# A change to a kernel

A Trainium2 kernel in raw Bass. Each change is traced through the code before it is run; then its result is given, and at the end why.

## The inputs

From the reference program:

~~~python
kernel_name = 'mk_adaln_ffn_d2_seqx_r4_50f7b5'
~~~

The reference program's inputs, by name, type and shape:

~~~text
x: float32 [64, 64, 1024]
cond_512: float32 [64, 128]
L0_cond_weights: float32 [4, 64, 64, 3]
L0_cond_biases: float32 [4, 64]
L0_cond_mod_w: float32 [4, 64, 128]
L0_cond_mod_b: float32 [4, 64]
L0_ffn_identity: float32 [1024, 1024]
L1_cond_weights: float32 [4, 64, 64, 3]
L1_cond_biases: float32 [4, 64]
L1_cond_mod_w: float32 [4, 64, 128]
L1_cond_mod_b: float32 [4, 64]
L1_ffn_W_base: float32 [1024, 1024]
L1_ffn_b_base: float32 [1024]
L1_ffn_lora_A: float32 [16, 8, 1024]
L1_ffn_lora_B: float32 [16, 1024, 8]
L1_ffn_router_W: float32 [16, 1024]
L1_ffn_router_b: float32 [16]
L1_ffn_domain_prior: float32 [16]
L1_ffn_active: int32 [4]
~~~

## The kernel

This version passes the check below. Parts that the changes do not touch are left out, as marked.

~~~python
from contextlib import ExitStack
import concourse.bass as bass
import numpy as np
from concourse import mybir
ALU = mybir.AluOpType
ACT = mybir.ActivationFunctionType
F32 = mybir.dt.float32
F32R = mybir.dt.float32r
I32 = mybir.dt.int32
AX_X = mybir.AxisListType.X
NB, C, L = 64, 64, 1024
P = 128
NPAIR = NB // 2
# ... lines 14 to 16 left out
PAD = 2
NSH = 2 * PAD + 1
MINI = 8
MH = MINI // 2
CHUNKS = L // P
# ... lines 22 to 24 left out
E_TOT, E_ACT, R = 16, 4, 8
ZR = E_ACT * R
NZ = ZR + E_ACT
# ... lines 28 to 35 left out
def ffn_outs(pairs):
    return 2 * pairs + 2
def stores(pairs):
    return 16 * pairs + 16
def build(nc, a):
    with ExitStack() as ctx:
# ... lines 42 to 45 left out
        bank = [ctx.enter_context(nc.psum_tensor(f"bank{i}", [P, 512], F32)) for i in range(8)]
        comp_ps, conv_ps, ffn_ps, lora_ps = bank[0:2], bank[2:4], bank[4:6], bank[6]
# ... lines 48 to 50 left out
        ident = sb("ident", [P, P])
# ... lines 52 to 70 left out
        tst_h, tst_l = sb("tst_h", [P, 5, P], F32R), sb("tst_l", [P, 5, P], F32R)
        dmv_h, dmv_l = sb("dmv_h", [P, 4, P], F32R), sb("dmv_l", [P, 4, P], F32R)
        ends = sb("ends", [P, NPAIR, 2, MINI])
# ... lines 74 to 83 left out
        f_in = [sb(f"f_in{i}", [P, L]) for i in range(2)]
        fw_h = sb("fw_h", [P, CHUNKS, L], F32R)
        fw_l = sb("fw_l", [P, CHUNKS, L], F32R)
        xraw = sb("xraw", [P, 2, L])
        xres = sb("xres", [P, L])
        xout = sb("xout", [P, L])
# ... lines 90 to 95 left out
        tw = [sb(f"tw{h}", [P, 2, NSH, 2, C], F32R) for h in range(2)]
# ... lines 97 to 102 left out
        ct_h = sb("ct_h", [P, CHUNKS, 2, C], F32R)
        ct_l = sb("ct_l", [P, CHUNKS, 2, C], F32R)
# ... lines 105 to 119 left out
        ar = sb("ar", [P, CHUNKS, 2 * NZ], F32R)
        fold = sb("fold", [2 * NZ, NZ])
        z_sum = sb("z_sum", [2 * NZ, P])
# ... lines 123 to 128 stand in the diff
        gate = sb("gate", [P, 16])
        za = sb("za", [P, ZR])
        zcat = sb("zcat", [P, P])
        zt = sb("zt", [P, P], F32R)
        layers = [
            dict(x=a["x"], out=x1, w=a["L0_cond_weights"], b=a["L0_cond_biases"],
                            mw=a["L0_cond_mod_w"], mb=a["L0_cond_mod_b"], f=a["L0_ffn_identity"], lora=False),
# ... lines 136 to 142 stand in the diff
                 "t_ready blur_ready mst_ready split_hi split_ready t_lo conv_acc c_mid c_edge ct_acc ct_hi ct_ready ffn_acc ffn_out stored").split()
        for n, ly in enumerate(layers):
            ly["s"] = {k: sem(f"{k}_{n}") for k in names}
# ... lines 146 to 148 left out
        zs = {k: sem(k) for k in (
            "style_acc pack_ready lora_in ident_made iota_made bias_row_moved ln_in ln_ready sel_ready bt_acc bt_ready ar_acc "
            "lora_late ar_ready bb_acc bb_ready z_acc logit_ready exp_ready zcat_ready zt_acc zt_ready zeroed sta_zero fold_made z_out fold_acc").split()}
        block = ctx.enter_context(nc.Block())
        @block.sync
        def _(sp):
            def load_params(ly):
                s = ly["s"]
                for g in range(2):
                    sp.dma_start(w_in[half(g)], ly["w"].rearrange("l o i k -> o l i k")).then_inc(s["params"], 16)
                    sp.dma_start(mw_in[half(g)], ly["mw"].rearrange("l c s -> c l s")).then_inc(s["params"], 16)
                    sp.dma_start(modb[half(g)], ly["mb"].rearrange("l c -> c l"), allow_slow_non_contiguous=True).then_inc(s["params"], 16)
                    sp.dma_start(bias[half(g)], ly["b"].rearrange("l c -> c l"), allow_slow_non_contiguous=True).then_inc(s["params"], 16)
            def load_lora():
                for dst, src in ((act_i[:, :], a["L1_ffn_active"].unsqueeze(0).broadcast_to([P, E_ACT])),
                                 (a_in, a["L1_ffn_lora_A"].rearrange("e r h -> (e r) h")),
                                 (b_in, a["L1_ffn_lora_B"].rearrange("e (p g) r -> p e g r", g=CHUNKS)),
                                 (rb_in[:, :], a["L1_ffn_router_b"].unsqueeze(1)),
# ... lines 167 to 174 stand in the diff
                sp.dma_start(xraw[half(1), :, 0:L - 1], x_pair[j, :, :, 1:L]).then_inc(ly["s"]["x_load"], 16)
            def rows(t):
                return t.rearrange("(j h) c l -> j (h c) l", h=2)
            def load_res(ly, j):
                sp.dma_start(xres[:, :], rows(ly["x"])[j]).then_inc(ly["s"]["res_load"], 16)
            def store(ly, j):
                sp.dma_start(rows(ly["out"])[j], xout[:, :]).then_inc(ly["s"]["stored"], 16)
            first, second = layers
            sp.dma_start(style_in, a["cond_512"]).then_inc(first["s"]["params"], 16)
            load_params(first)
            for n, ly in enumerate(layers):
                s = ly["s"]
                sp.sem_inc(s["stored"], 16)
                if n:
                    sp.wait_ge(first["s"]["stored"], stores(NPAIR))
# ... lines 190 to 210 stand in the diff
                    load_x(ly, j)
                    sp.wait_ge(s["ffn_out"], ffn_outs(j - 1))
                    store(ly, j - 2)
                    load_res(ly, j - 1)
                sp.wait_ge(s["ffn_out"], ffn_outs(NPAIR - 1))
                store(ly, NPAIR - 2)
                load_res(ly, NPAIR - 1)
                if not n:
                    sp.wait_ge(s["x_ready"], 2 * NPAIR)
                    sp.wait_ge(s["stored"], stores(1))
                    load_x(second, 0)
                    sp.wait_ge(zs["bb_ready"], 1)
                    sp.dma_start(bb[97:98, :].bitcast(F32), b_part[96:97, :]).then_inc(zs["bias_row_moved"], 16)
                    for ec in range(2):
# ... lines 225 to 230 stand in the diff
            nc.gpsimd.memset(ident[:, :], 0.0).then_inc(zs["ident_made"], 1)
            pool.wait_ge(zs["ident_made"], 1)
            nc.gpsimd.affine_select(out=ident[:, :], in_=ident[:, :], compare_op=ALU.not_equal, fill=1.0, base=0,
# ... lines 234 to 243 left out
            for g in range(2):
                pool.wait_ge(zs["fold_made"], g + 1)
                nc.gpsimd.affine_select(out=fold[:, :], in_=fold[:, :], compare_op=ALU.not_equal, fill=1.0, base=-NZ * g,
                                        pattern=[[-1, NZ]], channel_multiplier=1).then_inc(zs["fold_made"], 1)
            for ly in layers:
# ... lines 249 to 259 left out
                def body(j, first=False):
                    split_low(j, 0)
                    split_low(j, 1)
                    if first:
                        pool.wait_ge(s["edge_ready"], 1)
                        if ly is not layers[0]:
                            pool.wait_ge(layers[0]["s"]["ct_acc"], 2 * NPAIR)
# ... lines 267 to 278 left out
        def _(act):
# ... lines 280 to 283 left out
            def prep_sqrt(ly):
                act.wait_ge(ly["s"]["dvar_ready"], 1)
                nc.scalar.activation(dsq, dvar[:, :, :], ACT.Sqrt).then_inc(ly["s"]["dsqrt"], 1)
# ... lines 287 to 305 left out
            def prep_late_loads(ly):
                act.wait_ge(ly["s"]["w2_ready"], 2)
                act.wait_ge(ly["s"]["modt_acc"], 1)
# ... lines 309 to 321 left out
            for n, ly in enumerate(layers):
# ... lines 323 to 328 left out
                def fw_high(g0, g1):
                    for g in range(g0, g1):
                        act.wait_ge(s["fw_acc"], g + 1)
                        dst = fw_h[:, 4 * (g % 2):4 * (g % 2) + 4, (g // 2) * P:(g // 2 + 1) * P]
                        nc.scalar.copy(dst, bank[6 + g % 2][:, :].rearrange("p (k e) -> p k e", k=4)).then_inc(s["fw_hi"], 1)
# ... lines 334 to 336 left out
                def x_high(j, first=False):
                    act.wait_ge(s["x_load"], 32 * j + 32)
                    if not first:
# ... lines 340 to 343 left out
                def compose_high(j, first=False, lora=False):
                    for h in range(2):
# ... lines 346 to 352 stand in the diff
                        nc.scalar.copy(z_sum[:, :], lora_ps[0:2 * NZ, 0:P]).then_inc(zs["z_out"], 1)
                    act.wait_ge(s["q_acc"], j + 1)
# ... lines 355 to 361 stand in the diff
                    for h in range(2):
                        w3_high(j + 1, h)
# ... lines 364 to 375 stand in the diff
                                             bias=beta[:, bass.ds(2 * j + h, 1)]).then_inc(s["c_mid"], 1)
                        if not h and step is not None:
                            prep(step)
                    if first:
                        fw_high(4, 2 * CHUNKS)
                    for part, ks in enumerate((slice(0, 6), slice(6, 8))):
                        if part and not first:
                            act.wait_ge(s["ffn_acc"], 2 * j)
                        for h in range(2):
                            if part:
                                act.wait_ge(s["ct_ready"], 4 * j + h + 1)
                            else:
                                act.wait_ge(s["ct_acc"], 2 * j + h + 1)
                            nc.scalar.copy(ct_h[:, ks, h, :],
# ... lines 390 to 393 left out
                def zt_out(j):
                    act.wait_ge(zs["zt_acc"], j + 1)
                    nc.scalar.copy(zt[0:98, :], lora_ps[0:98, 256:256 + P]).then_inc(zs["zt_ready"], 1)
# ... lines 397 to 412 left out
                if ly["lora"]:
                    act.wait_ge(zs["z_acc"], NPAIR)
                    nc.scalar.copy(z_sum[:, :], lora_ps[0:2 * NZ, 0:P]).then_inc(zs["z_out"], 1)
# ... lines 416 to 418 left out
        def _(dve):
# ... lines 420 to 422 left out
            def linker(n):
                def link(ins):
                    steps_done[n] += 1
                    ins.then_inc(layers[n]["s"]["chain"], 1)
                    dve.wait_ge(layers[n]["s"]["chain"], steps_done[n])
                return link
            def prep_squares(ly, link):
                s = ly["s"]
                dve.wait_ge(s["params"], 16 * (8 if ly["lora"] else 9))
                link(v.tensor_tensor(wsq[:, :, :, :], w_in[:, :, :, :], w_in[:, :, :, :], ALU.mult))
                v.tensor_reduce(wsum[:, :, :].rearrange("p l i -> p (l i)"),
                                wsq[:, :, :, :].rearrange("p l i k -> p (l i) k"), AX_X, ALU.add).then_inc(s["w2_ready"], 1)
# ... lines 435 to 437 left out
                last.then_inc(s["w2_ready"], 1)
            def prep_turned(ly, link):
# ... lines 440 to 443 left out
                dve.wait_ge(s["modt_acc"], 1)
                v.tensor_copy(mw_t, bank[6][:, :].rearrange("p (l c) -> p l c", l=NL)).then_inc(s["modt"], 1)
                dve.wait_ge(s["w2_acc"], 1)
                v.tensor_copy(wsum_t[:, :, :], bank[7][0:C, :].rearrange("p (l o) -> p l o", l=NL)).then_inc(s["modt"], 1)
            def prep_styles(ly, link):
                s, s_all = ly["s"], ly["s_all"]
                dve.wait_ge(s["s_acc"], 1)
                link(v.tensor_tensor(s_all[:, :, :], bank[6][:, 0:NL * NB].rearrange("p (l b) -> p l b", l=NL),
                                     modb[:, :].unsqueeze(2).broadcast_to([P, NL, NB]), ALU.add))
                v.tensor_tensor(ssq[:, :, :], s_all[:, :, :], s_all[:, :, :], ALU.mult).then_inc(s["s_ready"], 1)
            def prep_scales(ly, link):
                s = ly["s"]
                s_all, lam1, lam2, lam3, lam4, beta = (ly[k] for k in SCALES)
                dve.wait_ge(s["d_acc"], 1)
                v.tensor_scalar(dvar[:, :, :], bank[6][:, 0:NL * NB].rearrange("p (l b) -> p l b", l=NL),
                                SCALE * SCALE, EPS, ALU.mult, ALU.add).then_inc(s["dvar_ready"], 1)
                dve.wait_ge(s["dsqrt"], 1)
# ... lines 461 to 473 left out
            def prep_stationaries(ly, link):
# ... lines 475 to 493 left out
                if ly["lora"]:
                    dve.wait_ge(layers[0]["s"]["split_ready"], 3)
# ... lines 496 to 510 left out
            def prep_bias(ly, link, i):
                s = ly["s"]
                dve.wait_ge(s["bias_acc"], i + 1)
                lam, add, dst = ((ly["lam2"][:, :], add2[:, :], bc[0]), (ly["lam3"][:, 0:NB], add3[:, :], bc[1]),
                                 (ly["lam4"][:, :], bias[:, 3:4].broadcast_to([P, NB]), ly["beta"]))[i]
                link(v.tensor_tensor(bc[2][:, :], bank[6][:, 0:NB], lam, ALU.mult))
                v.tensor_tensor(dst[:, :], bc[2][:, :], add, ALU.add).then_inc(s["bias_ready"], 1)
# ... lines 518 to 550 left out
            def prep_b_rows(link):
                dve.wait_ge(zs["bb_acc"], 1)
                for g in range(2):
                    cols = slice(512 * g, 512 * g + 512)
# ... lines 555 to 559 left out
                v.tensor_tensor(b_part[96:97, :], bias_in, bb[96:97, :].bitcast(F32), ALU.subtract).then_inc(zs["bb_ready"], 1)
            def prep(i):
# ... lines 562 to 573 left out
                elif i == 5:
                    prep_bias(ly, link, 0)
                    prep_b_turned(0)
                    prep_bias(ly, link, 1)
                    prep_b_turned(1)
                    prep_prior(link)
                elif i == 6:
# ... lines 581 to 586 stand in the diff
                link = linker(n)
                dve.sem_inc(s["ffn_out"], 2)
                if n == 0:
                    for t in (pst[:, :, :, :], layers[0]["lam3"][:, :], layers[1]["lam3"][:, :], zcat[:, :]):
                        link(v.memset(t, 0.0))
                    v.memset(zcat[:, 96:98], 1.0)
                    for h in range(2):
                        v.memset(tw[h][half(0), :, 0, 1, :].bitcast(F32), 0.0)
                    link(v.memset(bb[:, :].bitcast(F32), 0.0))
                    prep_squares(ly, link)
                    prep_turned(ly, link)
                    prep_styles(ly, link)
# ... lines 599 to 605 stand in the diff
                        at = (slice(None), slice(4 * (g % 2), 4 * (g % 2) + 4), slice((g // 2) * P, (g // 2 + 1) * P))
                        v.tensor_tensor(fw_l[at], bank[6 + g % 2][:, :].rearrange("p (k e) -> p k e", k=4), fw_h[at].bitcast(F32),
                                        ALU.subtract).then_inc(s["fw_ready"], 1)
                def scaled(dst, ps, lam, add, shape, tmp):
                    link(v.tensor_tensor(tmp, ps, lam.broadcast_to(shape), ALU.mult))
                    return v.tensor_tensor(dst, tmp, add.broadcast_to(shape), ALU.add)
                tm = mtmp[:, :]
                def ends_0():
                    if ly["lora"]:
                        dve.wait_ge(zs["bias_row_moved"], 16)
                    for t in (x8, y8):
                        last = v.memset(t[:, :, :, 0::MH + 1], 0.0)
                    link(last)
                    dve.wait_ge(s["ends"], 32)
                    for p in range(2):
                        for h in range(2):
                            last = v.tensor_tensor(
                                x8[half(p), :, h::2, 1:1 + MH].rearrange("p e b m -> p b e m"), ends[half(h), :, :, p::2],
                                s_all[half(h), 0, h::2].unsqueeze(2).unsqueeze(3).broadcast_to([C, NPAIR, 2, MH]), ALU.mult)
                    last.then_inc(s["x8_ready"], 1)
                def ends_1():
                    dve.wait_ge(s["m1_acc"], 1)
                    for e in range(2):
                        last = scaled(y8[:, e, :, 1:1 + MH], bank[4][:, e * 256:e * 256 + 256].rearrange("p (b m) -> p b m", m=MH),
                                      lam1[:, :].unsqueeze(2), add1[:, :].unsqueeze(2), [P, NB, MH],
                                      tm[:, e * 256:e * 256 + 256].rearrange("p (b m) -> p b m", m=MH))
                    last.then_inc(s["y8_ready"], 1)
                    link(v.memset(z16[:, :, :, 0::2 * MH + 1], 0.0))
                def ends_2():
                    dve.wait_ge(s["m2_acc"], 1)
                    for q in range(2):
                        for e in range(2):
                            link(scaled(z16[:, e, :, 1 + q:1 + 2 * MH:2],
                                        bank[q][:, e * 256:e * 256 + 256].rearrange("p (b m) -> p b m", m=MH),
                                        lam2[:, :].unsqueeze(2), add2[:, :].unsqueeze(2), [P, NB, MH],
                                        tm[:, e * 256:e * 256 + 256].rearrange("p (b m) -> p b m", m=MH)))
                    v.tensor_tensor(z16[half(0), 0, :, 1], z16[half(0), 0, :, 1], add2q[half(0), :], ALU.subtract)
                    v.tensor_tensor(z16[half(1), 1, :, 2 * MH], z16[half(1), 1, :, 2 * MH], add2q[half(1), :],
                                    ALU.subtract).then_inc(s["z16_ready"], 1)
                    link(v.memset(u16[:, :, :, 0::2 * MH + 1], 0.0))
# ... lines 646 to 654 left out
                def ends_4():
# ... lines 656 to 659 left out
                    v.tensor_scalar(edge[:, :, :, :].rearrange("p b g m -> p (b g m)"), tm[:, 0:256], bias[:, 3:4], None,
                                    ALU.add).then_inc(s["edge_ready"], 1)
                def low(dst, ps, lam, high):
                    return stt(out=dst, in0=ps, scalar=lam, in1=high.bitcast(F32), op0=ALU.mult, op1=ALU.subtract)
                def w3_low(j, h):
                    dve.wait_ge(s["w3_hi"], 2 * j + h + 1)
                    low(w3_l[h][:, :], pst[:, :, :, :].rearrange("p a q c -> p (a q c)"), lam3[:, bass.ds(2 * j + h, 1)],
                        w3_h[h][:, :]).then_inc(s["w3_ready"], 1)
                def compose_low(j, lora=False, first=False):
                    for h in range(2):
                        dve.wait_ge(s["p_hi"], 2 * j + h + 1)
                        low(p_l[:, h, :, :].rearrange("p a c -> p (a c)"), comp_ps[h][:, 0:5 * C], lam2[:, bass.ds(2 * j + h, 1)],
# ... lines 672 to 707 stand in the diff
                        dve.wait_ge(s["ct_hi"], 4 * j + 2 * part + h + 1)
                        v.tensor_tensor(ct_l[:, ks, h, :], conv_ps[h][:, :].rearrange("p (k o) -> p k o", o=C)[:, ks, :],
                                        ct_h[:, ks, h, :].bitcast(F32), ALU.subtract).then_inc(s["ct_ready"], 1)
                GSTEPS = 7
                def gates(j):
# ... lines 713 to 716 left out
                    glink(v.tensor_tensor(gate[:, 0:4], lora_ps[:, P + ZR:P + NZ], const4[:, :], ALU.add), 1)
# ... lines 718 to 720 left out
                    glink(v.tensor_reduce(gate[:, 13:14], gate[:, 8:12], AX_X, ALU.add), 3)
                    glink(v.reciprocal(gate[:, 14:15], gate[:, 13:14]), 4)
                    glink(v.tensor_scalar(gate[:, 0:4], gate[:, 8:12], gate[:, 14:15], LORA_SCALE, ALU.mult, ALU.mult), 5)
                    glink(v.tensor_tensor(za[:, :].rearrange("p (e r) -> p e r", r=R),
                                          lora_ps[:, P:P + ZR].rearrange("p (e r) -> p e r", r=R),
                                          gate[:, 0:4].unsqueeze(2).broadcast_to([P, E_ACT, R]), ALU.mult), 6)
                    v.tensor_copy(zcat[:, 2 * ZR:3 * ZR].bitcast(F32R), za[:, :])
                    glink(v.tensor_copy(zcat[:, 0:ZR].bitcast(F32R), za[:, :]), 7)
                    v.tensor_tensor(zcat[:, ZR:2 * ZR], za[:, :], zcat[:, 0:ZR], ALU.subtract).then_inc(zs["zcat_ready"], 1)
# ... lines 730 to 742 stand in the diff
                    compose_low(j, ly["lora"])
# ... lines 744 to 751 stand in the diff
                        body(j)
                    for step in range(PREPS):
                        body(PREP + step, step)
                with dve.Fori(1 if n else PREP + PREPS, NPAIR) as j:
# ... lines 756 to 765 stand in the diff
            def three(out, wh, wl, xh, xl, start, stop):
                mm(out, wh, xh, start=start, stop=False, skip_group_check=True)
                mm(out, wh, xl, start=False, stop=False, skip_group_check=True)
                return mm(out, wl, xh, start=False, stop=stop, skip_group_check=True)
            flat = lambda t: t.rearrange("p q c -> p (q c)")
            def prep_mod(ly):
                s = ly["s"]
                pe.wait_ge(s["params"], 16 * (8 if ly["lora"] else 9))
                for l in range(NL):
                    last = nc.tensor.transpose(bank[6][:, l * P:(l + 1) * P], mw_in[:, l, :], ident[:, :])
                last.then_inc(s["modt_acc"], 1)
                pe.wait_ge(s["w2_ready"], 1)
                for l in range(NL):
                    last = mm(bank[7][0:C, l * P:(l + 1) * P], wsum[:, l, :], ident[:, :], start=True, stop=True)
                last.then_inc(s["w2_acc"], 1)
# ... lines 781 to 787 left out
            def prep_styles(ly):
                s = ly["s"]
                pe.wait_ge(s["modt"], 2)
                for l in range(NL):
                    last = mm(bank[6][:, l * NB:(l + 1) * NB], mw_t[:, l, :], style_t[:, :], start=True, stop=True)
                last.then_inc(s["s_acc"], 1)
                pe.wait_ge(s["w2_ready"], 2)
                prep_wt(ly, 0)
            def prep_demod(ly):
                s = ly["s"]
                pe.wait_ge(s["s_ready"], 1)
                for l in range(NL):
                    last = mm(bank[6][:, l * NB:(l + 1) * NB], wsum_t[:, l, :], ssq[half(0), l, :], start=True, stop=True)
                last.then_inc(s["d_acc"], 1)
                pe.wait_ge(s["wt_ready"], 1)
                prep_wt(ly, 1)
            def prep_bias(ly, i):
                s = ly["s"]
                if i:
                    pe.wait_ge(s["bias_ready"], i)
                else:
                    pe.wait_ge(s["mst_ready"], 1)
                steps = (((1, 3), m2, add1), (range(3), m3, bc[0]), (range(4), m4, bc[1]))[i]
                for k in steps[0]:
                    last = mm(bank[6][:, 0:NB], flat(steps[1][:, k, :, :]), steps[2][:, :], start=(k == steps[0][0]),
                              stop=(k == steps[0][-1]))
                last.then_inc(s["bias_acc"], 1)
# ... lines 815 to 841 left out
            def prep_between(i):
                if i == 1:
                    prep_styles(layers[1])
                elif i == 5:
                    prep_bias(layers[1], 1)
# ... lines 847 to 849 left out
            def prep_after(i):
                if i == 0:
                    prep_mod(layers[1])
                elif i == 1:
                    prep_demod(layers[1])
                elif i == 4:
                    prep_bias(layers[1], 0)
                    prep_b_turn(0)
# ... lines 858 to 863 stand in the diff
                    pe.wait_ge(zs["ident_made"], 2)
                    pe.wait_ge(s["params"], 16 * 9)
                    nc.tensor.transpose(bank[5][:, 0:NB], style_in, ident[0:NB, 0:NB]).then_inc(zs["style_acc"], 1)
# ... lines 867 to 877 stand in the diff
                            pe.wait_ge(s["bias_ready"], 3)
                            if ly["lora"]:
                                pe.wait_ge(zs["bb_ready"], 1)
# ... lines 881 to 887 stand in the diff
                    pe.wait_ge(s["mst_ready"], 1)
                    if n:
                        pe.wait_ge(layers[0]["s"]["ffn_out"], ffn_outs(NPAIR))
                    for sh in range(3):
                        last = mm(bank[4][:, :], flat(m1[:, sh, :, :]), x8[:, :, :, sh:sh + MH].rearrange("p e b m -> p (e b) m"),
                                  start=(sh == 0), stop=(sh == 2))
                    last.then_inc(s["m1_acc"], 1)
                def ends_2():
                    pe.wait_ge(s["y8_ready"], 1)
                    pe.wait_ge(s["t_ready"], 2)
                    for i, (q, sh) in enumerate(((1, 1), (0, 0), (1, 0), (0, -1))):
                        last = mm(bank[q][:, :], flat(m2[:, i, :, :]),
                                  y8[:, :, :, 1 + sh:1 + sh + MH].rearrange("p e b m -> p (e b) m"),
                                  start=(i < 2), stop=(i >= 2))
                    last.then_inc(s["m2_acc"], 1)
# ... lines 903 to 918 left out
                def stage_p(j):
                    for h in range(2):
                        pe.wait_ge(s["w3_ready"], 2 * j + h + 1)
                        for g in range(2):
                            last = three(comp_ps[h][:, g * C:(g + 4) * C], w3_h[h][:, g * P:(g + 1) * P],
                                         w3_l[h][:, g * P:(g + 1) * P], flat2(dmv_h, g), flat2(dmv_l, g), g == 0, g == 1)
                        last.then_inc(s["p_acc"], 1)
                def stage_q(j):
                    pe.wait_ge(s["p_ready"], 2 * j + 2)
                    out = comp_ps[0][:, :].rearrange("p (h r c) -> p h r c", h=2, c=C)
                    for i, (t, rs) in enumerate(Q_STEPS):
                        a0, cnt = 2 * rs[0] - t + 2, len(rs)
                        src = slice(a0, a0 + 2 * cnt - 1, 2)
                        last = three(out[:, :, rs[0] + 2:rs[0] + 2 + cnt, :], qst_h[:, 1 - t, :], qst_l[:, 1 - t, :],
# ... lines 933 to 944 stand in the diff
                    pe.wait_ge(s["t_ready"], 2 * j + h + 1)
                    pe.wait_ge(s["x_ready"], 2 * j + h + 1)
                    if not first:
                        pe.wait_ge(s["ct_ready"], 4 * j)
                    for u in range(NSH):
                        last = three(conv_ps[h][:, :], flat(tw[h][:, 0, u, :, :]), flat(tw[h][:, 1, u, :, :]),
                                     x_h[h][:, u:u + HL], x_l[h][:, u:u + HL], u == 0, u == NSH - 1)
                    last.then_inc(s["conv_acc"], 1)
                def stage_turn(j):
                    for h in range(2):
                        pe.wait_ge(s["c_mid"], 2 * j + h + 1)
                        pe.wait_ge(s["c_edge"], 2 * j + h + 1)
# ... lines 957 to 979 stand in the diff
                        mm(lora_ps[:, P:P + NZ], z_sum[:, :], fold[:, :], start=True, stop=True).then_inc(zs["fold_acc"], 1)
                def turn_z(j):
# ... lines 982 to 1043 stand in the diff
                    with pe.Fori(1, PREP) as j:
                        body(j)
                    for step in range(PREPS):
# ... lines 1047 to 1058 stand in the diff
def kernel(**inputs):
    import concourse.bacc as _bacc
    from concourse import mybir as _mybir
# ... lines 1062 to 1072 left out
~~~

## The check

Each version is built for the chip and then run in the instruction-level simulator with its race detector on. The run must end, and the outputs must be finite and agree with the reference within bounds. A version can fail by a data race, a semaphore race, a deadlock, NaN or inf, wrong values, a read of memory that it has not written, or a refusal by the build. The simulator fills memory that was never written with NaN and refuses most reads of bytes that still belong to an earlier tile.

## Change 1, to the kernel above

~~~diff
--- before.py
+++ after.py
@@ -123,6 +123,7 @@
         bb = sb("bb", [P, L], F32R)
         b_part = win[1][:, 0:L]
         b_pack = b_part.rearrange("p (g e r) -> p g e r", g=CHUNKS, e=E_TOT)
+        f_rows = [f_in[0], f_in[1], xres, xout]
         a_in, r_in, bias_in = f_in[0][:, :], win[0][0:E_TOT, 0:L], win[0][96:97, 0:L]
         b_in = f_in[1][:, :].rearrange("p (e g r) -> p e g r", e=E_TOT, g=CHUNKS)
         b_t = f_in[1]
@@ -136,7 +137,7 @@
             dict(x=x1, out=a["out"], w=a["L1_cond_weights"], b=a["L1_cond_biases"],
                             mw=a["L1_cond_mod_w"], mb=a["L1_cond_mod_b"], f=a["L1_ffn_W_base"], lora=True),
         ]
-        names = ("params ends f_load0 f_load1 modt_acc modt s_acc s_ready w2_acc w2_ready d_acc dvar_ready dsqrt "
+        names = ("params ends f_load0 f_load1 f_load2 f_load3 modt_acc modt s_acc s_ready w2_acc w2_ready d_acc dvar_ready dsqrt "
                  "wt_acc wt_ready x8_ready m1_acc y8_ready m2_acc z16_ready m3_acc u16_ready "
                  "m4_acc edge_ready bias_acc bias_ready fw_acc fw_hi fw_ready chain "
                  "x_load res_load x_hi x_ready w3_hi w3_ready p_acc p_hi p_ready q_acc q_hi q_ready t_acc t_hi "
@@ -167,8 +168,7 @@
                                  (pr_in[:, :], a["L1_ffn_domain_prior"].unsqueeze(1))):
                     sp.dma_start(dst, src).then_inc(zs["lora_in"], 16)
             def load_f(ly, ec):
-                sp.dma_start(f_in[ec % 2][:, :], ly["f"][ec * P:(ec + 1) * P, :]
-                             ).then_inc((ly["s"]["f_load0"], ly["s"]["f_load1"])[ec % 2], 16)
+                sp.dma_start(f_rows[ec % 4][:, :], ly["f"][ec * P:(ec + 1) * P, :]).then_inc(ly["s"][f"f_load{ec % 4}"], 16)
             def load_x(ly, j):
                 x_pair = ly["x"].rearrange("(j h) c l -> j c h l", h=2)
                 sp.dma_start(xraw[half(0)], x_pair[j]).then_inc(ly["s"]["x_load"], 16)
@@ -190,21 +190,21 @@
                 for e in range(2):
                     sp.dma_start(ends[:, :, e, :], rows(ly["x"])[:, :, e * (L - MINI):e * (L - MINI) + MINI]
                                  .rearrange("j r l -> r j l")).then_inc(s["ends"], 16)
+                for ec in ((3,) if n else range(4)):
+                    load_f(ly, ec)
                 if not n:
-                    for ec in range(2):
-                        load_f(ly, ec)
                     load_x(ly, 0)
-                for ec in range(2, CHUNKS):
-                    sp.wait_ge(s["fw_acc"], 2 * (ec - 1))
+                for ec in range(4, CHUNKS):
+                    sp.wait_ge(s["fw_acc"], 2 * (ec - 3))
                     load_f(ly, ec)
-                    if ec == 3:
+                    if ec == 4:
                         sp.wait_ge(s["x_ready"], 2)
                         load_x(ly, 1)
-                        load_res(ly, 0)
+                sp.wait_ge(s["fw_acc"], 2 * CHUNKS)
+                load_res(ly, 0)
                 if not n:
                     sp.wait_ge(s["edge_ready"], 1)
                     load_params(second)
-                    sp.wait_ge(s["fw_acc"], 2 * CHUNKS)
                     load_lora()
                 with sp.Fori(2, NPAIR) as j:
                     sp.wait_ge(s["x_ready"], 2 * j)
@@ -225,6 +225,8 @@
                         load_f(second, ec)
                 sp.wait_ge(s["ffn_out"], ffn_outs(NPAIR))
                 store(ly, NPAIR - 1)
+                if not n:
+                    load_f(second, 2)
             sp.wait_ge(s["stored"], stores(NPAIR))
         @block.gpsimd
         def _(pool):
@@ -346,7 +348,7 @@
                         act.wait_ge(s["p_acc"], 2 * j + h + 1)
                         nc.scalar.activation(p_h[:, h, :, :].rearrange("p a c -> p (a c)"), comp_ps[h][:, 0:5 * C], ACT.Copy,
                                              scale=lam2[:, bass.ds(2 * j + h, 1)]).then_inc(s["p_hi"], 1)
-                    if first:
+                    if first and n == 0:
                         fw_high(0, 2)
                     if lora:
                         act.wait_ge(zs["z_acc"], j)
@@ -355,7 +357,7 @@
                     for h in range(2):
                         nc.scalar.activation(q_h[:, h, :], comp_ps[0][:, 4 * C * h:4 * C * (h + 1)], ACT.Copy,
                                              scale=lam1[:, bass.ds(2 * j + h, 1)]).then_inc(s["q_hi"], 1)
-                    if first:
+                    if first and n == 0:
                         fw_high(2, 4)
                     if lora:
                         gate_exp(j - 1)
@@ -364,12 +366,14 @@
                     x_high(j, first)
                     for h in range(2):
                         act.wait_ge(s["t_acc"], 2 * j + h + 1)
-                        nc.scalar.activation(tw[h][:, 0, :, 0, :], comp_ps[h][:, 0:NSH * C].rearrange("p (u c) -> p u c", c=C),
+                        nc.scalar.activation(tw[h][:, 0, :, 0, :], comp_ps[1 - h][:, 0:NSH * C].rearrange("p (u c) -> p u c", c=C),
                                              ACT.Copy, scale=s_all[:, 0, bass.ds(2 * j + h, 1)]).then_inc(s["t_hi"], 1)
                     if lora:
                         zt_out(j - 1)
                 def conv_out(j, first=False, step=None):
                     for h in range(2):
+                        if first and n and h:
+                            fw_high(0, 4)
                         act.wait_ge(s["conv_acc"], 2 * j + h + 1)
                         nc.scalar.activation(conv[h][:, 2:HL - 2], conv_ps[h][:, 2:HL - 2], ACT.Identity,
                                              scale=lam4[:, bass.ds(2 * j + h, 1)],
@@ -581,6 +585,14 @@
                     prep_bias(ly, link, 2)
                     prep_rows(link)
                     prep_b_rows(link)
+            def ffn_result(ly, j, e):
+                s = ly["s"]
+                dve.wait_ge(s["ffn_acc"], 2 * j + e + 1)
+                if not e:
+                    dve.wait_ge(s["res_load"], 16 * j + 16)
+                    dve.wait_ge(s["stored"], stores(j))
+                v.tensor_tensor(xout[:, 512 * e:512 * e + 512], ffn_ps[e][:, :], xres[:, 512 * e:512 * e + 512],
+                                ALU.add).then_inc(s["ffn_out"], 1)
             for n, ly in enumerate(layers):
                 s = ly["s"]
                 s_all, lam1, lam2, lam3, lam4, beta = (ly[k] for k in SCALES)
@@ -599,7 +611,6 @@
                     prep_scales(ly, link)
                     prep_stationaries(ly, link)
                     prep_split(ly, link)
-                    prep_bias(ly, link, 0)
                 def fw_low(g0, g1):
                     for g in range(g0, g1):
                         dve.wait_ge(s["fw_hi"], g + 1)
@@ -672,36 +683,29 @@
                             p_h[:, h, :, :].rearrange("p a c -> p (a c)")).then_inc(s["p_ready"], 1)
                     if first:
                         if ly is layers[0]:
-                            for i in (1, 2):
+                            for i in range(3):
                                 prep_bias(ly, link, i)
-                        fw_low(0, 2)
+                            fw_low(0, 2)
                     dve.wait_ge(s["q_hi"], 2 * j + 2)
                     for h in range(2):
                         low(q_l[:, h, :], comp_ps[0][:, 4 * C * h:4 * C * (h + 1)], lam1[:, bass.ds(2 * j + h, 1)],
                             q_h[:, h, :]).then_inc(s["q_ready"], 1)
-                    if first:
+                    if first and n == 0:
                         fw_low(2, 4)
                     if lora:
                         gates(j - 1)
                     for h in range(2):
                         w3_low(j + 1, h)
-                    if first:
+                    if first and n == 0:
                         ends_0()
                     for h in range(2):
                         dve.wait_ge(s["t_hi"], 2 * j + h + 1)
-                        low(tw[h][:, 1, :, 0, :], comp_ps[h][:, 0:NSH * C].rearrange("p (u c) -> p u c", c=C),
+                        low(tw[h][:, 1, :, 0, :], comp_ps[1 - h][:, 0:NSH * C].rearrange("p (u c) -> p u c", c=C),
                             s_all[:, 0, bass.ds(2 * j + h, 1)], tw[h][:, 0, :, 0, :]).then_inc(s["t_lo"], 1)
                         dve.wait_ge(s["t_lo"], 2 * j + h + 1)
                         v.tensor_copy(tw[h][half(1), :, :, 1, :], tw[h][half(0), :, :, 0, :].bitcast(F32))
                         v.tensor_copy(tw[h][half(0), :, 1:NSH, 1, :], tw[h][half(1), :, 0:NSH - 1, 0, :].bitcast(F32)
                                       ).then_inc(s["t_ready"], 1)
-                def ffn_result(j, e):
-                    dve.wait_ge(s["ffn_acc"], 2 * j + e + 1)
-                    if not e:
-                        dve.wait_ge(s["res_load"], 16 * j + 16)
-                        dve.wait_ge(s["stored"], stores(j))
-                    v.tensor_tensor(xout[:, 512 * e:512 * e + 512], ffn_ps[e][:, :], xres[:, 512 * e:512 * e + 512],
-                                    ALU.add).then_inc(s["ffn_out"], 1)
                 def turned_low(j, part):
                     ks = (slice(0, 6), slice(6, 8))[part]
                     for h in range(2):
@@ -730,13 +734,23 @@
                 for h in range(2):
                     w3_low(0, h)
                 compose_low(0, first=True)
-                ends_1()
-                ends_2()
-                fw_low(4, 8)
+                if n:
+                    for e in range(2):
+                        ffn_result(layers[0], NPAIR - 1, e)
+                    fw_low(0, 8)
+                    ends_0()
+                    ends_1()
+                    fw_low(8, 10)
+                    ends_2()
+                    fw_low(10, 12)
+                else:
+                    ends_1()
+                    ends_2()
+                    fw_low(4, 10)
                 ends_3()
-                fw_low(8, 12)
+                fw_low(10 + 2 * n, 14)
                 ends_4()
-                fw_low(12, 16)
+                fw_low(14, 16)
                 for part in range(2):
                     turned_low(0, part)
                 def body(j, step=None):
@@ -744,8 +758,8 @@
                     if step is not None:
                         prep(step)
                     turned_low(j, 0)
-                    ffn_result(j - 1, 0)
-                    ffn_result(j - 1, 1)
+                    ffn_result(ly, j - 1, 0)
+                    ffn_result(ly, j - 1, 1)
                     turned_low(j, 1)
                 if n == 0:
                     with dve.Fori(1, PREP) as j:
@@ -756,10 +770,10 @@
                     body(j)
                 if n == 0:
                     prep_split(layers[1], linker(1))
-                if ly["lora"]:
+                if n:
                     gates(NPAIR - 1)
-                for e in range(2):
-                    ffn_result(NPAIR - 1, e)
+                    for e in range(2):
+                        ffn_result(ly, NPAIR - 1, e)
         @block.tensor
         def _(pe):
             mm = nc.tensor.matmul
@@ -858,6 +872,36 @@
                 elif i == 5:
                     prep_bias(layers[1], 2)
                     prep_rows()
+            ctf = lambda t, k: t[:, k, :, :].rearrange("p h o -> p (h o)")
+            def ffn_chunk(ly, j, k, es=(0, 1)):
+                for e in es:
+                    cols = slice(512 * e, 512 * e + 512)
+                    last = three(ffn_ps[e][:, :], ctf(ct_h, k), ctf(ct_l, k), fw_h[:, k, cols], fw_l[:, k, cols],
+                                 k == 0, k == CHUNKS - 1 and not ly["lora"])
+                return last
+            def ffn_begin(ly, j):
+                s = ly["s"]
+                pe.wait_ge(s["ct_ready"], 4 * j + 2)
+                if ly["lora"]:
+                    pe.wait_ge(s["ct_ready"], 4 * j + 4)
+                    for k in range(CHUNKS):
+                        for part in (ct_h, ct_l):
+                            last = mm(lora_ps[0:2 * NZ, 0:P], ar[:, k, :], ctf(part, k), start=(k == 0 and part is ct_h),
+                                      stop=(k == CHUNKS - 1 and part is ct_l), skip_group_check=True)
+                    last.then_inc(zs["z_acc"], 1)
+                pe.wait_ge(s["ffn_out"], ffn_outs(j))
+            def ffn_end(ly, j):
+                s = ly["s"]
+                pe.wait_ge(s["ct_ready"], 4 * j + 4)
+                for e in range(2):
+                    for k in (CHUNKS - 2, CHUNKS - 1):
+                        last = ffn_chunk(ly, j, k, (e,))
+                    if ly["lora"]:
+                        if not e:
+                            pe.wait_ge(zs["zt_ready"], j + 1)
+                        last = mm(ffn_ps[e][:, :], zt[0:98, :], bb[0:98, 512 * e:512 * e + 512], start=False, stop=True,
+                                  skip_group_check=True)
+                    last.then_inc(s["ffn_acc"], 1)
             for n, ly in enumerate(layers):
                 s = ly["s"]
                 if n == 0:
@@ -867,11 +911,10 @@
                     prep_mod(ly)
                     prep_styles(ly)
                     prep_demod(ly)
-                    prep_bias(ly, 0)
                 def turn_weights(g0, g1):
                     for g in range(g0, g1):
                         ec = g // 2
-                        pe.wait_ge((s["f_load0"], s["f_load1"])[ec % 2], 16 * (ec // 2 + 1))
+                        pe.wait_ge(s[f"f_load{ec % 4}"], 16 * (ec // 4 + 1))
                         if g >= 2:
                             pe.wait_ge(s["fw_ready"], g - 1)
                         elif g == 0:
@@ -881,7 +924,7 @@
                         for k in range(4):
                             ck = 4 * (g % 2) + k
                             last = nc.tensor.transpose(bank[6 + g % 2][:, k * P:(k + 1) * P],
-                                                       f_in[ec % 2][:, 256 * (ck // 2) + ck % 2:256 * (ck // 2) + 256:2], ident[:, :])
+                                                       f_rows[ec % 4][:, 256 * (ck // 2) + ck % 2:256 * (ck // 2) + 256:2], ident[:, :])
                         last.then_inc(s["fw_acc"], 1)
                 def ends_1():
                     pe.wait_ge(s["x8_ready"], 1)
@@ -933,12 +976,12 @@
                                      p_h[:, :, src, :], p_l[:, :, src, :], i == 0, i == 3)
                     last.then_inc(s["q_acc"], 1)
                 def stage_t(j):
-                    pe.wait_ge(s["q_ready"], 2 * j + 2)
-                    for h in range(2):
+                    for h in range(2):
+                        pe.wait_ge(s["q_ready"], 2 * j + h + 1)
                         for i, (d, rs) in enumerate(T_STEPS):
                             u0, cnt = (d + 2 * rs[0]) // 2 + 2, len(rs)
                             src = slice((rs[0] + 2) * C, (rs[0] + 2 + cnt) * C)
-                            last = three(comp_ps[h][:, u0 * C:(u0 + cnt) * C], tst_h[:, d + 2, :], tst_l[:, d + 2, :],
+                            last = three(comp_ps[1 - h][:, u0 * C:(u0 + cnt) * C], tst_h[:, d + 2, :], tst_l[:, d + 2, :],
                                          q_h[:, h, src], q_l[:, h, src], i == 0, i == len(T_STEPS) - 1)
                         last.then_inc(s["t_acc"], 1)
                 def stage_conv(j, h, first=False):
@@ -957,23 +1000,6 @@
                         for k in range(HL // P):
                             last = nc.tensor.transpose(conv_ps[h][:, k * P:(k + 1) * P], conv[h][:, k * P:(k + 1) * P], ident[:, :])
                         last.then_inc(s["ct_acc"], 1)
-                ctf = lambda t, k: t[:, k, :, :].rearrange("p h o -> p (h o)")
-                def ffn_chunk(j, k, es=(0, 1)):
-                    for e in es:
-                        cols = slice(512 * e, 512 * e + 512)
-                        last = three(ffn_ps[e][:, :], ctf(ct_h, k), ctf(ct_l, k), fw_h[:, k, cols], fw_l[:, k, cols],
-                                     k == 0, k == CHUNKS - 1 and not ly["lora"])
-                    return last
-                def ffn_begin(j):
-                    pe.wait_ge(s["ct_ready"], 4 * j + 2)
-                    if ly["lora"]:
-                        pe.wait_ge(s["ct_ready"], 4 * j + 4)
-                        for k in range(CHUNKS):
-                            for part in (ct_h, ct_l):
-                                last = mm(lora_ps[0:2 * NZ, 0:P], ar[:, k, :], ctf(part, k), start=(k == 0 and part is ct_h),
-                                          stop=(k == CHUNKS - 1 and part is ct_l), skip_group_check=True)
-                        last.then_inc(zs["z_acc"], 1)
-                    pe.wait_ge(s["ffn_out"], ffn_outs(j))
                 def fold_z(j):
                     if ly["lora"]:
                         pe.wait_ge(zs["z_out"], j + 1)
@@ -982,62 +1008,76 @@
                     if ly["lora"]:
                         pe.wait_ge(zs["zcat_ready"], j + 1)
                         nc.tensor.transpose(lora_ps[:, 256:256 + P], zcat[:, :], ident[:, :]).then_inc(zs["zt_acc"], 1)
-                def ffn_end(j):
-                    pe.wait_ge(s["ct_ready"], 4 * j + 4)
-                    for e in range(2):
-                        for k in (CHUNKS - 2, CHUNKS - 1):
-                            last = ffn_chunk(j, k, (e,))
-                        if ly["lora"]:
-                            if not e:
-                                pe.wait_ge(zs["zt_ready"], j + 1)
-                            last = mm(ffn_ps[e][:, :], zt[0:98, :], bb[0:98, 512 * e:512 * e + 512], start=False, stop=True,
-                                      skip_group_check=True)
-                        last.then_inc(s["ffn_acc"], 1)
                 if ly["lora"]:
                     pe.wait_ge(zs["bias_row_moved"], 16)
                     pe.wait_ge(zs["fold_made"], 3)
                 pe.wait_ge(s["split_ready"], 1)
+                if n:
+                    ffn_begin(layers[0], NPAIR - 1)
+                    ffn_chunk(layers[0], NPAIR - 1, 0)
                 stage_p(0)
-                if n == 0:
-                    for i in (1, 2):
+                if n:
+                    ffn_chunk(layers[0], NPAIR - 1, 1)
+                else:
+                    for i in range(3):
                         prep_bias(ly, i)
-                turn_weights(0, 2)
+                    turn_weights(0, 2)
                 pe.wait_ge(s["split_ready"], 2)
                 stage_q(0)
-                turn_weights(2, 4)
+                if n:
+                    for k in (2, 3):
+                        ffn_chunk(layers[0], NPAIR - 1, k)
+                else:
+                    turn_weights(2, 4)
                 pe.wait_ge(s["split_ready"], 3)
                 stage_t(0)
-                ends_1()
-                stage_conv(0, 0, True)
+                if n:
+                    for k in (4, 5):
+                        ffn_chunk(layers[0], NPAIR - 1, k)
+                    ffn_end(layers[0], NPAIR - 1)
+                    stage_conv(0, 0, True)
+                    turn_weights(0, 4)
+                    stage_conv(0, 1, True)
+                    turn_weights(4, 8)
+                    ends_1()
+                    turn_weights(8, 10)
+                else:
+                    ends_1()
+                    stage_conv(0, 0, True)
                 ends_2()
-                stage_conv(0, 1, True)
-                turn_weights(4, 8)
+                if not n:
+                    stage_conv(0, 1, True)
+                    turn_weights(4, 10)
+                else:
+                    turn_weights(10, 12)
                 ends_3()
-                turn_weights(8, 12)
+                turn_weights(10 + 2 * n, 14)
                 ends_4()
-                turn_weights(12, 16)
+                turn_weights(14, 16)
                 pe.wait_ge(s["fw_ready"], 2 * CHUNKS)
                 stage_turn(0)
                 pe.wait_ge(s["edge_ready"], 1)
                 def body(j, step=None):
                     stage_p(j)
-                    ffn_begin(j - 1)
-                    ffn_chunk(j - 1, 0)
+                    ffn_begin(ly, j - 1)
+                    ffn_chunk(ly, j - 1, 0)
+                    if not ly["lora"]:
+                        ffn_chunk(ly, j - 1, 1, (0,))
                     stage_q(j)
                     fold_z(j - 1)
-                    for k in (1, 2):
-                        ffn_chunk(j - 1, k)
+                    ffn_chunk(ly, j - 1, 1, (0, 1) if ly["lora"] else (1,))
+                    ffn_chunk(ly, j - 1, 2)
                     stage_t(j)
                     for k in (3, 4):
-                        ffn_chunk(j - 1, k)
+                        ffn_chunk(ly, j - 1, k)
                     turn_z(j - 1)
                     stage_conv(j, 0)
                     if step is not None:
                         prep_between(step)
                     stage_conv(j, 1)
-                    ffn_chunk(j - 1, 5)
+                    ffn_chunk(ly, j - 1, 5)
                     stage_turn(j)
-                    ffn_end(j - 1)
+                    ffn_end(ly, j - 1)
                     if step is not None:
                         prep_after(step)
                 if n == 0:
@@ -1047,12 +1087,13 @@
                         body(PREP + step, step)
                 with pe.Fori(1 if n else PREP + PREPS, NPAIR) as j:
                     body(j)
-                ffn_begin(NPAIR - 1)
-                fold_z(NPAIR - 1)
-                for k in range(CHUNKS - 2):
-                    ffn_chunk(NPAIR - 1, k)
-                turn_z(NPAIR - 1)
-                ffn_end(NPAIR - 1)
+                if n:
+                    ffn_begin(ly, NPAIR - 1)
+                    fold_z(NPAIR - 1)
+                    for k in range(CHUNKS - 2):
+                        ffn_chunk(ly, NPAIR - 1, k)
+                    turn_z(NPAIR - 1)
+                    ffn_end(ly, NPAIR - 1)
 _INS = ['x', 'cond_512', 'L0_cond_weights', 'L0_cond_biases', 'L0_cond_mod_w', 'L0_cond_mod_b', 'L0_ffn_identity',
         'L1_cond_weights', 'L1_cond_biases', 'L1_cond_mod_w', 'L1_cond_mod_b', 'L1_ffn_W_base', 'L1_ffn_b_base',
         'L1_ffn_lora_A', 'L1_ffn_lora_B', 'L1_ffn_router_W', 'L1_ffn_router_b', 'L1_ffn_domain_prior', 'L1_ffn_active']
~~~

### Trace

1. The diff in order.
- `f_rows` = f_in[0], f_in[1], xres, xout, with two new semaphores per layer, `f_load2` and `f_load3`. `load_f` indexes modulo 4.
- SP: rows 0 to 3 are loaded early in layer 0. Layer 1 gets row 2 after layer 0's last store is issued and row 3 at its own start. The `fw_acc` thresholds change, and `load_res(ly, 0)` moves behind all turns.
- ACT: `fw_high(0, 4)` of layer 1 moves into `conv_out`. The T stage reads `comp_ps[1 - h]`.
- DVE: `ffn_result` takes a layer, and layer 0's last result moves into layer 1. `prep_bias(…, 0)` moves, `ends_0` of layer 1 moves later, and the `fw_low` groups change.
- PE: the FFN helpers are hoisted, layer 0's last FFN is spread over layer 1's start, `stage_t` changes banks and waits, and chunk 1 is split by e.

2. Semaphore count. Each layer now has 61 names, so 122; `zs` adds 27. That makes 149 plus a few hidden ones, against the 256 on the core, of which some are reserved. It fits. `f_rows` adds no SBUF.

3. Weight rows in layer 0. ec=4 overwrites f_in[0] after `fw_acc` >= 2, which is both turns of ec 0. ec=5 waits for 4, ec=6 for 6 (xres, ec 2 turned), and ec=7 for 8 (xout, ec 3 turned). PE waits `16 * (ec // 4 + 1)`: 16 for ec 0 to 3, 32 for ec 4 to 7, one DMA in flight per semaphore. `load_res(ly, 0)` writes xres after `fw_acc` 16. The first `ffn_result` writes xout only after `ffn_acc` 1, which PE raises behind every turn. `load_lora` also stays behind `fw_acc` 16.

4. Do rows 2 and 3 of layer 1 hit live data? Row 2 lands in xres after `sp.wait_ge(s["ffn_out"], ffn_outs(NPAIR))` = 66, so both halves of xres have been read. Row 3 lands in xout after `stored` >= stores(32) = 528, the final store having read xout. Rows 0 and 1 are still issued after `bb_ready`. Closed. Any hidden tile that shares xres or xout is not in the printed lines.

5. T stage on swapped banks. `stage_q` waits `p_ready` 2j+2, so comp_ps[1] has been read when T h=0 writes it. T h=0 needs q_h and q_l of half 0: `q_ready` 2j+1 gives q_l[0], and DVE waited `q_hi` 2j+2 before it. T h=1 writes comp_ps[0] after `q_ready` 2j+2, when ACT and DVE have finished both halves of Q. ACT and DVE both read `comp_ps[1 - h]`, matching the writer. While PE writes bank 0, ACT and DVE read bank 1, so the same-bank collision the Trainium skill's PSUM page describes does not arise.

6. Does `stage_p(j + 1)` overwrite T's output? The w3 lows come before the T lows, so `w3_ready` is no guard. The guard is `stage_conv(j, 0)` and `(j, 1)`, which wait `t_ready` 2j+1 and 2j+2 before the next `stage_p`. `ends_2`, writing banks 0 and 1, waits `t_ready` 2. Good.

7. `prep_bias(0)` in layer 0. PE: stage_p(0), then i = 0, 1, 2, with i=0 waiting `mst_ready`. DVE: after both P lows, i = 0, 1, 2, each waiting `bias_acc` i+1; PE's i=1 waits `bias_ready` 1. The orders match. `turn_weights` g=0 waits `bias_ready` 3, so bank 6 is free.

8. Layer 0's first pass. DVE: fw 0..3, ends_0, T lows, ends_1, ends_2, fw 4..9, ends_3, fw 10..13, ends_4, fw 14..15. PE: turns 0..3, T, ends_1, conv 0, ends_2, conv 1, turns 4..9, ends_3, turns 10..13, ends_4, turns 14..15. Turn g=10 waits `fw_ready` 9, met by the group before. No cycle. SP's `x_ready` 2 wait at ec=4 needs only ACT and Pool after turns 0..3, whose rows are loaded.

9. Can PE enter layer 1 without `ffn_out` 66? `ffn_begin(layers[0], 31)` waits for ffn_outs(31) = 64; DVE's body(31) computes result 30, giving 2 + 62 = 64. `bias_row_moved` comes from SP after its wait for 64 as well. `split_ready` of layer 1 comes from Pool, after `prep_split(layers[1], …)` at DVE's layer 0 tail raises `split_hi`. None needs 66.

10. DVE in layer 1 does w3 lows and `compose_low(0)`, then waits `ffn_acc` 63 and 64. PE raises those in `ffn_end` after stage_t(0), whose inputs precede that wait on DVE. ACT no longer blocks on `fw_high` inside `compose_high`. `x_high` needs x pair 0, loaded by SP earlier. Loads of xres reach 16*32 = 512 and the `stored` threshold is stores(31) = 512. So 66 arrives, SP stores, then loads ends and row 3.

11. Layer 1 interleave. PE: conv 0, turns 0..3, conv 1, turns 4..7, ends_1, turns 8, 9, ends_2, turns 10, 11, ends_3, 12, 13, ends_4, 14, 15. ACT: conv_out h=0, fw_high 0..3, conv_out h=1, fw_high 4..15. DVE: fw 0..7, ends_0, ends_1, fw 8, 9, ends_2, fw 10, 11, ends_3, fw 12, 13, ends_4, fw 14, 15. Turn 2 waits `fw_ready` 1, for which ACT needs only conv 0. Turn 6 waits `f_load3` 16, available after result 31. Turn 8 waits 7, turn 10 waits 9, turn 12 waits 11. Every demand has an earlier supplier.

12. Can layer 1 overwrite data of the delayed FFN? fw_h is written after `fw_acc` 1, from PE behind `ffn_end`; matmuls complete in program order by the Trainium skill's TensorE page. fw_l follows `fw_hi`. ct_h follows layer 1's `ct_acc`, later still. conv_ps is rewritten with `first=True`, but `ffn_end` waited for layer 0 `ct_ready` 128, so its last readers are done. ffn_ps[0] is bank[4]; `ends_1` waits `ffn_out` 66. x8 and y8 writes now come after `ffn_acc` 64, so even a hidden share with ct would be ordered.

13. Split chunk 1. Layer 0: chunk 0 both e, (1, e=0), stage_q, (1, e=1), chunk 2. k=0 starts each bank once, and each bank receives k 0..7. Layer 1's tail for layer 0 runs 0, 1, 2, 3, 4, 5, then 6 and 7 in `ffn_end`; stop is set at k=7 since layer 0 is not lora. Helpers take `ly` explicitly. The lora path keeps its fold and turn order.

14. Weighing. No fault follows from the printed lines. The riskiest new access is row 3 of layer 1 into xout, closed by `sp.wait_ge(first["s"]["stored"], stores(NPAIR))`; next is fw_h overwritten near layer 0's last FFN, closed by `act.wait_ge(s["fw_acc"], g + 1)`. Hidden aliases of x8, xres or xout remain a small doubt. The forecast is that the version passes.

Verdict before the run: it passes the check (chance of passing: 85 in 100).

### Result

The version passed the check.

## Why change 1 passed

A near version failed with a data race:

~~~text
PsumBankConflict: PSUM bank conflict (core 0): PE WRITE(bank0) and the earlier DVE READ(bank0) both use PSUM bank 0, partitions 0-31, and nothing orders them: the earlier instruction is DVE instruction #75 and engine PE is only synchronized with DVE instructions through #74.
[cut]
~~~

From that version to this one:

~~~diff
--- before.py
+++ after.py
@@ -367,5 +367,5 @@
                     for h in range(2):
                         act.wait_ge(s["t_acc"], 2 * j + h + 1)
-                        nc.scalar.activation(tw[h][:, 0, :, 0, :], comp_ps[h][:, 0:NSH * C].rearrange("p (u c) -> p u c", c=C),
+                        nc.scalar.activation(tw[h][:, 0, :, 0, :], comp_ps[1 - h][:, 0:NSH * C].rearrange("p (u c) -> p u c", c=C),
                                              ACT.Copy, scale=s_all[:, 0, bass.ds(2 * j + h, 1)]).then_inc(s["t_hi"], 1)
                     if lora:
@@ -701,5 +701,5 @@
                     for h in range(2):
                         dve.wait_ge(s["t_hi"], 2 * j + h + 1)
-                        low(tw[h][:, 1, :, 0, :], comp_ps[h][:, 0:NSH * C].rearrange("p (u c) -> p u c", c=C),
+                        low(tw[h][:, 1, :, 0, :], comp_ps[1 - h][:, 0:NSH * C].rearrange("p (u c) -> p u c", c=C),
                             s_all[:, 0, bass.ds(2 * j + h, 1)], tw[h][:, 0, :, 0, :]).then_inc(s["t_lo"], 1)
                         dve.wait_ge(s["t_lo"], 2 * j + h + 1)
@@ -982,5 +982,5 @@
                             u0, cnt = (d + 2 * rs[0]) // 2 + 2, len(rs)
                             src = slice((rs[0] + 2) * C, (rs[0] + 2 + cnt) * C)
-                            last = three(comp_ps[h][:, u0 * C:(u0 + cnt) * C], tst_h[:, d + 2, :], tst_l[:, d + 2, :],
+                            last = three(comp_ps[1 - h][:, u0 * C:(u0 + cnt) * C], tst_h[:, d + 2, :], tst_l[:, d + 2, :],
                                          q_h[:, h, src], q_l[:, h, src], i == 0, i == len(T_STEPS) - 1)
                         last.then_inc(s["t_acc"], 1)
~~~

The tightest place is `stage_t`. Its wait was loosened from `2 * j + 2` for both halves to `pe.wait_ge(s["q_ready"], 2 * j + h + 1)`, so T for h=0 may start when only the first `q_l` half is done. DVE may then still read the second half, `comp_ps[0][:, 4 * C * h:4 * C * (h + 1)]` with h=1, from bank 0.

The write to `comp_ps[1 - h]` keeps this right. T h=0 goes to bank 1, whose P readers finished before `p_ready` reached 2j+2. T h=1 goes to bank 0 only after `q_ready` 2j+2. ACT and DVE read `comp_ps[1 - h]` to match.

The near version wrote `comp_ps[h]`. Its message has a PE write of bank 0 unordered with DVE instruction #75, PE being synchronized only through #74. Likely #74 is the `q_l` low of half 0, #75 that of half 1, and the write is the first T matmul. T covers columns 0 to 319 and half 1 starts at 256, so bytes overlap as well as the bank.

The rule is in the message. The Trainium skill's PSUM page agrees: two engines on one bank and quadrant at once collide. On a chip that would be an error and wrong data (not run).

The trace in hindsight. The forecast was right. Step 5 decided it: it gave T h=0 bank 1, ordered by `p_ready` 2j+2, and T h=1 bank 0, ordered by `q_ready` 2j+2. The near run confirms that this swap carries the weight. Step 14 ranked row 3 into xout as the riskiest access, while the near fault lies at the T banks. Steps 4 and 14 left open whether unseen tiles share xres, xout or x8; the pass settles that for the simulator only. Step 8 rested on left-out Pool lines for `x_ready`, and the run ended without a deadlock.

To carry over. When a wait on both halves becomes a wait per half, list every reader of each PSUM bank still running at the earlier start, and check that the first write goes to the bank whose readers an earlier wait already covers.
